# Transformer layer: causal rotary attention, output projection, gated int8-weight FFN, normalisation

A Trainium2 kernel in raw Bass, and a series of changes to it. Each change is traced through the code, then its result is given.

The kernel walks 64 batch-head pairs as a software pipeline. In one `run(n, ...)` of eight slots it scores head n, finishes the attention of head n-1, projects and rotates Q and K of head n+1, splits the weights of head n+2 and makes V for the next pair. Values are held as a float32r high part, written by the scalar engine (ACT), and a low part, subtracted by the vector engine or by gpsimd (Pool); SP and ACT issue the loads, and the tensor engine (PE) works in PSUM banks `S`, `TP`, `O` and `PJ`. Every engine executes the same `sequence_timelines`, and only semaphores order one engine against another; helpers such as `n_four`, `n_step` and `n_v` compute the counts to wait for from n. From the last head's run on, eight row groups pass through normalisation, the gated FFN and a second normalisation.

## The inputs

The reference program's inputs, by name, type and shape:

~~~text
L0_attn_x: float32 [4, 1024, 256]
L0_attn_Wq: float32 [256, 2048]
L0_attn_bq: float32 [2048]
L0_attn_Wk: float32 [256, 2048]
L0_attn_bk: float32 [2048]
L0_attn_Wv: float32 [256, 2048]
L0_attn_bv: float32 [2048]
L0_attn_Wo: float32 [2048, 256]
L0_attn_bo: float32 [256]
L0_ffn_w_gate: int8 [256, 1024]
L0_ffn_w_up: int8 [256, 1024]
L0_ffn_w_down: int8 [1024, 256]
L0_ffn_s_gate: float32 [1024]
L0_ffn_s_up: float32 [1024]
L0_ffn_s_down: float32 [256]
~~~

## The kernel

This version passes the check below. Parts that the changes do not touch are left out, as marked.

~~~python
import numpy as np
import concourse.bass as bass
from concourse import mybir
F32, F32R, BF16, I8 = mybir.dt.float32, mybir.dt.float32r, mybir.dt.bfloat16, mybir.dt.int8
ACT, ALU, AX = mybir.ActivationFunctionType, mybir.AluOpType, mybir.AxisListType
B, N, DIM = 4, 1024, 256
H, D = 16, 128
P = 128
KT = DIM // P
NT = N // P
GQ = 512
TPG = GQ // P
HEADS = B * H
PAIRS = HEADS // 2
INTER = 1024
JT = INTER // P
FG = B * N // GQ
SCALE = D ** -0.5
EPS = 1e-5
MASKED = -1e38
WQKV = 3 * KT * P
def layer(nc, x_rows, x_cols, w_heads, bias_qk, bias_v, wo_heads, bias_o, wg8, wu8, wd8, s_gate, s_up,
          s_down, rope_cos, rope_sin, ident_in, mask_in, out):
    def sb(name, shape, dt=F32):
        return nc.alloc_sbuf_tensor(name, shape, dt)
    def pb(name, cols):
        return nc.alloc_psum_tensor(name, [P, cols], F32)
    def sem(name):
        return nc.alloc_semaphore(name)
    recip_d = nc.dram_tensor("recip_d", (2, GQ), F32).ap()
    attn_d = nc.dram_tensor("attn_d", (B, P, NT, DIM), F32).ap()
# ... lines 32 to 36 left out
    W = [sb(f"W{s}", [P, 2, 2, KT, P], F32R) for s in "AB"]
    WV = sb("WV", [P, 2, KT, 2, P], F32R)
    WO = sb("WO", [P, 2, 2, DIM], F32R)
    QK = [sb(f"QK{s}", [P, 2, 2, N], F32R) for s in "AB"]
    V = [sb(f"V{s}", [P, 2, NT, 2 * P], F32R) for s in "AB"]
    OT = [sb(f"OT{s}", [P, 2, N], F32R) for s in "AB"]
    prob_at = [[P * sum(TPG * g + z + 1 for z in range(i)) for i in range(TPG + 1)] for g in range(2)]
    prob = [sb(f"prob{g}", [P, prob_at[g][TPG]]) for g in range(2)]
    PT = sb("PT", [P, 2, 2, GQ], F32R)
# ... lines 46 to 48 left out
    proj = sb("proj", [P, 2, GQ])
    swap = sb("swap", [P, 2, GQ])
    rot = sb("rot", [P, 4, GQ])
    norm_o = sb("norm_o", [P, 2, GQ])
    recip_b = sb("recip_b", [P, 2, GQ])
# ... lines 54 to 73 left out
    S = [pb("S0", N), pb("S1", N)]
    TP = [pb("TP0", GQ), pb("TP1", GQ)]
    O = pb("O", GQ)
    PJ = pb("PJ", GQ)
# ... lines 78 to 87 left out
    exped, pt_hi, chunk_sb, rot_hi, v_hi, o_hi = (
        sem(n) for n in ("exped", "pt_hi", "chunk_sb", "rot_hi", "v_hi", "o_hi"))
    maxed, pt_lo, cos_done, rot_done, v_lo, o_norm, recip_ok, added = (
        sem(n) for n in ("maxed", "pt_lo", "cos_done", "rot_done", "v_lo", "o_norm", "recip_ok", "added"))
    bias_at, bias_o_at, o_biased = sem("bias_at"), sem("bias_o_at"), sem("o_biased")
    sin_done, rot_lo, o_lo = (sem(n) for n in ("sin_done", "rot_lo", "o_lo"))
    swapped = [sem("swapped0"), sem("swapped1")]
    recip_out = sem("recip_out")
    recip_in = [sem("recip_in0"), sem("recip_in1")]
    def n_scored(n, s):
        return 8 * n + (s + 1)
    def score_view(a, s):
        if s == TPG:
            return a.rearrange("p (b c) -> p b c", b=2)[:, :, 0:(s + 1) * P // 2]
        return a[:, 0:(s + 1) * P]
    def row_view(a, s):
        return a.rearrange("p (b c) -> p b c", b=2) if s == TPG else a
    def n_step(n, k):
        return 12 * n + (k + 1 - 8)
    def n_four(m, c):
        return 4 * m + (c + 1)
    def n_w(m, q):
        return 2 * m + (q + 1)
    def n_pair(n, par):
        return n + 2 if par == 0 else n + 1
    def n_v(n, par, i):
        return 2 * n_pair(n, par) + (i + 1)
    def n_v_all(head, par):
        return 2 * head + (4 if par == 0 else 2)
    def makes_v(n):
        return not (isinstance(n, int) and n >= HEADS - 2)
    def v_group(n, par, s):
        if isinstance(n, int) and n < 0:
            return s - 4 if s >= 4 else None
        return {4: 2 * par, 6: 2 * par + 1}.get(s) if makes_v(n) else None
    def n_x(b, half):
        return b * 2 + (half + 1)
    def qk_part(w):
        return w[:, 0:2 * KT * P].rearrange("p (q t c) -> p q t c", q=2, t=KT)
    def v_part(w):
        return w[:, :, 2 * KT * P:].rearrange("h p (t c) -> p h t c", t=KT)
    def by_head(part):
        return WV[:, part, :, :, :].rearrange("p t h c -> p h t c")
    def half_resid(b):
        return resid[:, bass.ds((b & 1) * NT, NT), :]
    def halves(a, part, half):
        return (a if part is None else a[:, part])[:, :, half * GQ:(half + 1) * GQ]
    def n_group(n, g):
        return 2 * n + (g + 1)
    def n_made(n, i):
        return 2 * (n - 2) + (i + 1)
    def n_added(n, i):
        return 2 * (n - 2) + (4 + i + 1)
    def wait(e, s, value):
        if not (isinstance(value, int) and value <= 0):
            e.wait_ge(s, value)
    def n_has(n, project):
        return project and not (isinstance(n, int) and n + 2 >= HEADS)
    def w_piece(n, s):
        return s - (4 if isinstance(n, int) and n < 0 else 2)
    def output_of(n, par, s, out_proj):
        if not out_proj:
            return None
        if par == 0:
            slots = {2: 0, 3: 1, 6: 2, 7: 3} if isinstance(n, int) and n == HEADS else {2: 0, 3: 1}
        else:
            slots = {1: 2, 2: 3}
        return (n - par, slots[s]) if s in slots else None
    def output_bank(s):
        return S[(s + 1) % 2][:, GQ:]
    def step(k):
        g, j = (1, k) if k < 8 else (0, k - 8)
        return g, j, max(0, j - TPG * g) * P
    def sequence_timelines(e, run):
        def four(first, next_x=None):
            run(first, 0, 0, True, True, True, True)
            run(first + 1, 1, 0, True, True, True, True)
            run(first + 2, 0, 1, True, True, True, True, next_x)
            run(first + 3, 1, 1, True, True, True, True, next_x)
        run(-1, 1, 1, False, False, True, False)
        run(0, 0, 0, True, False, True, False)
        run(1, 1, 0, True, True, True, False)
        run(2, 0, 1, True, True, True, True)
        run(3, 1, 1, True, True, True, True)
        with e.Fori(1, H // 4 - 1) as it:
            four(it * 4)
        with e.Fori(0, B - 1) as b:
            four(b * H + (H - 4), b + 1)
            with e.Fori(1, H // 4) as it:
                four(b * H + it * 4 + (H - 4))
        run(HEADS - 4, 0, 0, True, True, True, True)
        run(HEADS - 3, 1, 0, True, True, True, True)
        run(HEADS - 2, 0, 1, True, True, True, True)
        run(HEADS - 1, 1, 1, True, True, False, True)
        run(HEADS, 0, 0, False, True, False, True)
    free_v = [V[0][:, a, :, :].rearrange("p t d -> p (t d)") for a in range(2)]
    ffn_w = [xT[:, a, :, :].rearrange("p t n -> p (t n)") for a in range(2)] + [free_v[0]]
    x1T = [t.rearrange("p (a t q) -> p a t q", a=2, t=KT)
           for t in (free_v[1], OT[0][:, :, :].rearrange("p a n -> p (a n)"))]
    fuse = [q[:, :, :, :].rearrange("p a b n -> p (a b n)").rearrange("p (a j q) -> p a j q", a=2, q=GQ)
            for q in QK]
    fuse_f, silu = proj, swap
    down_s = norm_o[:, :, :].rearrange("p b (t c) -> p b t c", c=DIM)
    down_psum = [x[:, :].rearrange("p (t c) -> p t c", c=DIM) for x in (O, PJ)]
    x1 = rot[:, :, 0:DIM]
    w8_in, w_ready, half_in, x1_in = (sem(n) for n in ("w8_in", "w_ready", "half_in", "x1_in"))
    summed, measured, averaged, eps_in, powed = (
        [sem(f"{n}{w}") for w in (1, 2)] for n in ("summed", "measured", "averaged", "eps_in", "powed"))
    x1_done, y_done, out_done = (sem(n) for n in ("x1_done", "y_done", "out_done"))
    normalised = (x1_done, y_done)
    xt_up, xt_hi, xt_lo, gate_up, silued, fused, fuse_hi, fuse_lo, downed, down_read = (
        sem(n) for n in ("xt_up", "xt_hi", "xt_lo", "gate_up", "silued", "fused", "fuse_hi", "fuse_lo", "downed",
                         "down_read"))
    DOWN_AFTER = {0: [-2], 1: [-1], 2: [], 3: [0, 1], 4: [2], 5: [3], 6: [4], 7: [5]}
    late_rows = [p[:, 0:tiles * DIM].rearrange("p (t c) -> p t c", c=DIM) for p, tiles in ((prob[1], 12), (prob[0], 4))]
    def rows(g, t, count=1):
        if g < 2:
            held = resid[:, g * TPG + t:g * TPG + t + count, :]
        elif g < 5:
            held = late_rows[0][:, (g - 2) * TPG + t:(g - 2) * TPG + t + count, :]
        elif g == 5:
            held = late_rows[1][:, t:t + count, :]
        else:
            held = resid[:, (g - 4) * TPG + t:(g - 4) * TPG + t + count, :]
        return held.rearrange("p a c -> p (a c)")
    def groups(run):
        for g in range(FG):
            run(g, g % 2, g == 0, g < FG - 1)
    with nc.Block() as block:
        @block.sync
        def _(sp):
            for half, loaded in ((0, x_first), (1, x_in)):
                sp.dma_start(halves(x_raw, None, half), x_cols[0][:, :, half * GQ:(half + 1) * GQ].rearrange(
                    "t p n -> p t n")).then_inc(loaded, 16)
            for dst, src in ((bqk[:, :, :], bias_qk), (cos_t[:, :], rope_cos), (sin_t[:, :], rope_sin),
                             (ident[:, :], ident_in), (rot[:, 0, 0:P], mask_in), (bv_t[:, :], bias_v),
                             (sg_t[:, 0, :], s_gate), (sg_t[:, 1, :], s_up),
                             (bo_b[:, :], bias_o.to_broadcast([P, DIM])),
                             (sd_b[:, :], s_down.to_broadcast([P, DIM]))):
                sp.dma_start(dst, src).then_inc(consts_in, 16)
            def run(n, par, vb, own, prev, project, out_proj, next_x=None):
                for s in range(8):
                    if project and s < 4:
                        m, c = n + 1, s
                        sp.wait_ge(chunk_sb, n_four(m, c))
                        for lo, hi in ((0, D // 2), (D // 2, 0)):
                            sp.dma_start(swap[lo:lo + D // 2, c % 2, :],
                                         proj[hi:hi + D // 2, c % 2, :]).then_inc(swapped[c % 2], 16)
                    if isinstance(n, int) and n == 0 and s == 6:
                        for b in range(2):
                            sp.dma_start(resid[:, b * NT:(b + 1) * NT, :], x_rows[b]).then_inc(resid_in, 16)
                    if isinstance(n, int) and n == HEADS - 2 and s == 0:
                        sp.wait_ge(x_lo, n_x(B - 1, 1))
                        for i, src in enumerate((wg8, wu8, wd8)):
                            sp.dma_start(w32[:, i, :], src).then_inc(w8_in, 16)
                    if prev and s in (1, 2):
                        reciprocals(n - 1, 1, s == 1)
                    if own and s in (4, 5):
                        reciprocals(n, 0, s == 4)
                    if s == 0 and par == 0 and next_x is not None:
                        sp.wait_ge(x_lo, n_x(next_x - 1, 1))
                        sp.dma_start(x_raw[:, :, :], x_cols[bass.ds(next_x, 1)].rearrange("b t p n -> p (b t) n")
                                     ).then_inc(x_in, 16)
            def reciprocals(n, g, out_part):
                if out_part:
                    sp.wait_ge(recip_ok, n_group(n, g))
                    sp.dma_start(recip_d[g].rearrange("(p t) -> p t", p=P), recip[:, g, :]
                                 ).then_inc(recip_out, 16)
                else:
                    sp.wait_ge(recip_out, 16 * n_group(n, g))
                    sp.dma_start(recip_b[:, g, :], recip_d[g:g + 1, :].to_broadcast([P, GQ])
                                 ).then_inc(recip_in[g], 16)
# ... lines 260 to 268 left out
            sp.wait_ge(out_done, 16 * FG)
        @block.gpsimd
        def _(pool):
            def run(n, par, vb, own, prev, project, out_proj, next_x=None):
                m = n + 1
                for s in range(8):
                    if isinstance(n, int) and n == HEADS - 1 and s == 2:
                        inverse_root(0, 0)
                    if prev and par == 0 and s == 0:
                        pool.wait_ge(WO_hi, n >> 1)
                        nc.gpsimd.tensor_tensor(WO[:, :, 1, :], wo_raw[:, :, :], WO[:, :, 0, :].bitcast(F32),
                                                ALU.subtract).then_inc(WO_lo, 1)
                    if prev and s in (1, 7):
                        g = s // 4
                        q, o = (1 - par) , slice(g * GQ, (g + 1) * GQ)
                        pool.wait_ge(o_hi, n_group(n - 1, g))
                        nc.gpsimd.tensor_tensor(norm_o[:, g, :], norm_o[:, g, :],
                                                bias_o_m[:, q:q + 1].to_broadcast([P, GQ]),
                                                ALU.add).then_inc(o_biased, 1)
                        pool.wait_ge(o_biased, n_group(n - 1, g))
                        nc.gpsimd.tensor_tensor(OT[q][:, 1, o], norm_o[:, g, :], OT[q][:, 0, o].bitcast(F32),
                                                ALU.subtract).then_inc(o_lo, 1)
                    if project and 1 <= s < 5:
                        c = s - 1
                        pool.wait_ge(swapped[c % 2], 32 * (2 * m + (c // 2 + 1)))
                        half = slice((c // 2) * GQ, (c // 2 + 1) * GQ)
                        nc.gpsimd.tensor_tensor(swap[:, c % 2, :], swap[:, c % 2, :], sin_t[:, half],
                                                ALU.mult).then_inc(sin_done, 1)
                    if next_x is not None and par == 0 and s in (2, 5):
                        half = s // 4
                        pool.wait_ge(x_hi, n_x(next_x, half))
                        nc.gpsimd.tensor_tensor(halves(xT, 1, half), halves(x_raw, None, half),
                                                halves(xT, 0, half).bitcast(F32), ALU.subtract).then_inc(x_lo, 1)
                    if project and 3 <= s < 7:
                        c = s - 3
                        pool.wait_ge(rot_hi, n_four(m, c))
                        half = slice((c // 2) * GQ, (c // 2 + 1) * GQ)
                        q = QK[1 - par]
                        nc.gpsimd.tensor_tensor(q[:, c % 2, 1, half], rot[:, c, :],
                                                q[:, c % 2, 0, half].bitcast(F32),
                                                ALU.subtract).then_inc(rot_lo, 1)
                    if n_has(n, project) and w_piece(n, s) in range(2):
                        w_low(n + 2, par, w_piece(n, s))
                    if par == 0 and s == 1 and own and makes_v(n):
                        pool.wait_ge(wv_hi, (n >> 1) + 2)
                        nc.gpsimd.tensor_tensor(by_head(1), wv_raw[:, :, :, :], by_head(0).bitcast(F32),
                                                ALU.subtract).then_inc(wv_lo, 1)
            def w_low(m, buf, q):
                pool.wait_ge(w_hi, n_w(m, q))
                nc.gpsimd.tensor_tensor(W[buf][:, q, 1, :, :], w_raw[:, q, :, :],
                                        W[buf][:, q, 0, :, :].bitcast(F32), ALU.subtract).then_inc(w_lo, 1)
            pool.wait_ge(consts_in, 16 * 10)
            pool.wait_ge(w_lo, 2)
            pool.wait_ge(wv_lo, 1)
            pool.wait_ge(x_lo, 2)
            nc.gpsimd.memset(minus_half[:, :], -0.5).then_inc(half_in, 1)
            pool.wait_ge(half_in, 1)
            def inverse_root(w, g):
                pool.wait_ge(eps_in[w], g + 1)
                wait(pool, normalised[w], TPG * g)
                nc.gpsimd.tensor_tensor(rstd[:, w, :], var_eps[:, w, :], minus_half[:, :], ALU.pow
                                        ).then_inc(powed[w], 1)
            sequence_timelines(pool, run)
            def group(g, par, first, more):
                for j in range(JT):
                    pool.wait_ge(fuse_hi, 8 * g + (j + 1))
                    nc.gpsimd.tensor_tensor(fuse[j % 2][:, 1, j // 2, :], fuse_f[:, j % 2, :],
                                            fuse[j % 2][:, 0, j // 2, :].bitcast(F32),
                                            ALU.subtract).then_inc(fuse_lo, 1)
                    if more and j == 1:
                        inverse_root(0, g + 1)
                    if not first and j == 4:
                        inverse_root(1, g - 1)
            groups(group)
            inverse_root(1, FG - 1)
        @block.scalar
        def _(act):
            copy = lambda o, i: nc.scalar.activation(o, i, ACT.Copy)
            act.dma_start(w_raw[:, :, :, :], qk_part(w_heads[0])).then_inc(W_in, 16)
            act.dma_start(wv_raw[:, :, :, :], v_part(w_heads[0:2])).then_inc(WV_in, 16)
            def x_high(b, half):
                if isinstance(b, int) and half == 0:
                    act.wait_ge(x_first, 16)
                else:
                    act.wait_ge(x_in, b * 16 + 16)
                copy(halves(xT, 0, half), halves(x_raw, None, half)).then_inc(x_hi, 1)
            def w_high(m, buf, q):
                act.wait_ge(W_in, 16 * (m + 1))
                copy(W[buf][:, q, 0, :, :].rearrange("p t c -> p (t c)"),
                     w_raw[:, q, :, :].rearrange("p t c -> p (t c)")).then_inc(w_hi, 1)
            def head_column(m):
                return slice(m % H, m % H + 1) if isinstance(m, int) else bass.ds(m & (H - 1), 1)
            def projection_bias(m, buf):
                nc.scalar.copy(bias_m[:, buf, :], bqk[:, :, head_column(m)].rearrange("p b h -> p (b h)")
                               ).then_inc(bias_at, 1)
            def load_w(m):
                act.wait_ge(w_lo, n_w(m - 1, 1))
                src = w_heads[m % H] if isinstance(m, int) else \
                    w_heads[bass.ds(m & (H - 1), 1), :, :].rearrange("b p n -> (b p) n")
                act.dma_start(w_raw[:, :, :, :], qk_part(src)).then_inc(W_in, 16)
            def wv_high(pair):
                act.wait_ge(WV_in, 16 * (pair + 1))
                wait(act, v_made, 4 * pair)
                copy(by_head(0), wv_raw[:, :, :, :]).then_inc(wv_hi, 1)
            def load_wv(n):
                act.wait_ge(wv_lo, (n >> 1) + 2)
                src = w_heads[(n + 4) % H:(n + 4) % H + 2] if isinstance(n, int) else \
                    w_heads.rearrange("(a h) p n -> a h p n", h=2)[bass.ds(((n >> 1) + 2) & (H // 2 - 1), 1)
                                                                   ].rearrange("a h p n -> (a h) p n")
                act.dma_start(wv_raw[:, :, :, :], v_part(src)).then_inc(WV_in, 16)
# ... lines 379 to 386 left out
            projection_bias(0, 0)
            def run(n, par, vb, own, prev, project, out_proj, next_x=None):
                m, nxt = n + 1, 1 - par
                for s in range(8):
                    if s < 4:
                        if own:
                            softmax(n, s)
                        if project:
                            chunk_out(m, nxt, s)
                        if isinstance(n, int) and n == HEADS - 1:
                            ffn_weights(s)
                        if prev:
                            probs_hi(n, 2 * s)
                            probs_hi(n, 2 * s + 1)
                    if next_x is not None and par == 0 and s in (2, 5):
                        act.wait_ge(chunked, n_four(m, s // 4 * 2 + 1))
                        x_high(next_x, s // 4)
                    if s >= 4 and own:
# ... lines 405 to 407 left out
                    i = v_group(n, par, s)
                    if i is not None:
                        act.wait_ge(v_made, n_v(n, par, i))
                        if par == 0:
                            wait(act, attended, n_step(n, 7))
                        copy(V[1 - vb][:, 0, 2 * i:2 * i + 2, :], v_psum).then_inc(v_hi, 1)
                    if isinstance(n, int) and n == HEADS and s == 4:
                        for t in range(TPG):
                            fixed_x1(0, t)
                    if prev and s in (0, 4):
# ... lines 418 to 420 left out
                        act.wait_ge(bias_o_at, n)
                        if not isinstance(n, int) or n > 2:
                            act.wait_ge(added, n_added(n, -1) if par == 0 else n_added(n - 1, 2 * g + 1))
                        nc.scalar.activation(OT[nxt][:, 0, o], norm_o[:, g, :], ACT.Identity,
# ... lines 425 to 428 left out
                    if project and 3 <= s < 7:
                        c = s - 3
                        half = slice((c // 2) * GQ, (c // 2 + 1) * GQ)
                        act.wait_ge(rot_done, n_four(m, c))
                        copy(QK[nxt][:, c % 2, 0, half], rot[:, c, :]).then_inc(rot_hi, 1)
                    if n_has(n, project) and w_piece(n, s) in range(2):
                        w_high(n + 2, par, w_piece(n, s))
# ... lines 436 to 470 left out
            def probs_hi(n, k):
                g, j, c0 = step(k)
                act.wait_ge(transposed, n_step(n, k))
                wait(act, attended, n_step(n, k) - 2)
                copy(PT[:, k % 2, 0, c0:], TP[k % 2][:, c0:]).then_inc(pt_hi, 1)
            def softmax(n, s):
                g, i, cols = s // TPG, s % TPG, (s + 1) * P
                act.wait_ge(maxed, n_scored(n, s))
                wait(act, recip_ok, n_group(n - 1, g))
                row = prob[g][:, prob_at[g][i]:prob_at[g][i] + cols]
                nc.scalar.activation(row, row, ACT.Exp, bias=neg_max[:, s:s + 1], scale=-1.0,
                                     accum_out=row_sum[:, s:s + 1]).then_inc(exped, 1)
            def chunk_out(m, m_par, c):
                act.wait_ge(chunked, n_four(m, c))
                act.wait_ge(bias_at, m + 1)
                wait(act, rot_done, n_four(m, c) - 2)
                nc.scalar.activation(proj[:, c % 2, :], S[c % 2][:, GQ:], ACT.Identity,
                                     bias=bias_m[:, m_par, c % 2:c % 2 + 1],
                                     scale=SCALE if c % 2 == 0 else 1.0).then_inc(chunk_sb, 1)
            def ffn_weights(piece):
                i, cols = piece // 2, slice((piece % 2) * INTER, (piece % 2 + 1) * INTER)
                act.wait_ge(w8_in, 48)
                act.wait_ge(chunked, n_four(HEADS - 1, 3))
                copy(ffn_w[i][:, cols], w8[:, i, cols]).then_inc(w_ready, 1)
            def fixed_x1(g, t):
                act.wait_ge(x1_done, TPG * g + (t + 1))
                wait(act, xt_up, 2 * g)
                copy(x1[:, t, :], rows(g, t)).then_inc(x1_in, 1)
            def x1T_high(g, par, t):
                act.wait_ge(xt_up, KT * g + (t + 1))
                copy(x1T[par][:, 0, t, :], TP[t][:, :]).then_inc(xt_hi, 1)
# ... lines 502 to 517 left out
            groups(group)
        @block.vector
        def _(dve):
            sub = lambda o, a, b: nc.vector.tensor_tensor(o, a, b, ALU.subtract)
            dve.wait_ge(w_hi, 1)
            sub(W[0][:, 0, 1, :, :], w_raw[:, 0, :, :], W[0][:, 0, 0, :, :].bitcast(F32)).then_inc(w_lo, 1)
            for half in range(2):
                dve.wait_ge(x_hi, half + 1)
                sub(halves(xT, 1, half), halves(x_raw, None, half), halves(xT, 0, half).bitcast(F32)
                    ).then_inc(x_lo, 1)
                if half == 0:
                    dve.wait_ge(w_hi, 2)
                    sub(W[0][:, 1, 1, :, :], w_raw[:, 1, :, :], W[0][:, 1, 0, :, :].bitcast(F32)).then_inc(w_lo, 1)
                    dve.wait_ge(wv_hi, 1)
                    sub(by_head(1), wv_raw[:, :, :, :], by_head(0).bitcast(F32)).then_inc(wv_lo, 1)
            dve.wait_ge(consts_in, 16 * 10)
            nc.vector.tensor_scalar(bqk[:, 0, :], bqk[:, 0, :], SCALE, None, ALU.mult).then_inc(consts_ready, 1)
            nc.vector.memset(mask_row[:, 0:N - P], 0.0).then_inc(consts_ready, 1)
            nc.vector.tensor_copy(mask_row[:, N - P:], rot[:, 0, 0:P]).then_inc(consts_ready, 1)
            nc.vector.memset(zeros[:, :], 0.0).then_inc(consts_ready, 1)
            dve.wait_ge(consts_ready, 4)
            def run(n, par, vb, own, prev, project, out_proj, next_x=None):
                m, nxt = n + 1, 1 - par
                for s in range(8):
                    if isinstance(n, int) and n == 1 and s == 7:
                        dve.wait_ge(resid_in, 16 * 2)
                        nc.vector.memset(stats[:, 0, 0, :], 0.0).then_inc(added, 4)
                    if isinstance(n, int) and n == HEADS - 1:
                        if s == 0:
                            dve.wait_ge(attn_in, 16)
                            first_sums(0)
                        if s == 1:
                            moments(0, 0)
                        if s == 3:
                            normalise(0, 0)
                        if s == 5:
                            ffn_down_weights()
                    if isinstance(n, int) and n == HEADS and s == 5:
                        x1T_low(0, 0)
                    if own:
                        dve.wait_ge(scored, n_scored(n, s))
                        masked_scores(n, s)
                    if prev and s in (0, 4):
                        g = s // 4
                        dve.wait_ge(attended, n_step(n - 1, 11) if g == 0 else n_step(n, 7))
                        dve.wait_ge(recip_in[g], 16 * n)
                        wait(dve, o_lo, n_group(n - 1, g) - 2)
                        by_tile = lambda x: x.rearrange("d (t p) -> d t p", p=P)
                        nc.vector.tensor_tensor(by_tile(norm_o[:, g, :]), by_tile(O[:, :]),
                                                recip_b[:, g, :].rearrange("d (p t) -> d t p", p=P),
                                                ALU.mult).then_inc(o_norm, 1)
                    if s >= 4 and own:
                        probs_lo(n, s + 4)
                    i = v_group(n, par, s)
                    if i is not None:
                        dve.wait_ge(v_hi, n_v(n, par, i))
                        tiles = slice(2 * i, 2 * i + 2)
                        sub(V[1 - vb][:, 1, tiles, :], v_psum, V[1 - vb][:, 0, tiles, :].bitcast(F32)).then_inc(v_lo, 1)
                    if project and 2 <= s < 6:
                        c = s - 2
                        dve.wait_ge(sin_done, n_four(m, c))
                        dve.wait_ge(cos_done, n_four(m, c))
                        nc.vector.tensor_tensor(rot[:, c, :], rot[:, c, :], swap[:, c % 2, :],
                                                ALU.add).then_inc(rot_done, 1)
                    done = output_of(n, par, s, out_proj)
                    if done:
                        add_output(s, *done)
                    if s < 4 and prev:
                        probs_lo(n, 2 * s)
                    if s < 3 and project:
                        rotate_cos(s, m)
                    if s < 4 and prev:
                        probs_lo(n, 2 * s + 1)
                    if s == 3 and project:
                        rotate_cos(s, m)
                    if own and s == 4:
                        reciprocal(n, 0)
                    if prev and s == 0:
                        reciprocal(n - 1, 1)
            def masked_scores(n, s):
                g, i, cols = s // TPG, s % TPG, (s + 1) * P
                wait(dve, transposed, n_step(n, 7) if g else n_step(n - 1, 11))
                wait(dve, exped, n_scored(n - 1, s))
                dve.nop(nofuse=True)
                nc.vector.tensor_tensor_reduce(row_view(prob[g][:, prob_at[g][i]:prob_at[g][i] + cols], s),
                                               score_view(S[s % 2], s), row_view(mask_row[:, N - cols:], s),
                                               -1.0, -MASKED, ALU.add, ALU.min,
                                               neg_max[:, s:s + 1]).then_inc(maxed, 1)
            def probs_lo(n, k):
                g, j, c0 = step(k)
                dve.wait_ge(pt_hi, n_step(n, k))
                sub(PT[:, k % 2, 1, c0:], TP[k % 2][:, c0:],
                    PT[:, k % 2, 0, c0:].bitcast(F32)).then_inc(pt_lo, 1)
            def add_output(s, n, i):
                dve.wait_ge(wo_made, n_made(n, i))
                dve.wait_ge(added, n_added(n, -1))
                if isinstance(n, int):
                    at = ((n - 2) // H % 2) * NT + 2 * i
                    into = resid[:, at:at + 2, :]
                else:
                    into = resid[:, bass.ds((((n - 2) >> 4) & 1) * NT + 2 * i, 2), :]
                if i == 0:
                    dve.wait_ge(resid_in, (((n - 2) >> 4) + 2) * 16)
                into = into.rearrange("p a c -> p (a c)")
                nc.vector.tensor_tensor(into, into, output_bank(s), ALU.add).then_inc(added, 1)
            def rotate_cos(c, m):
                half = slice((c // 2) * GQ, (c // 2 + 1) * GQ)
                dve.wait_ge(chunk_sb, n_four(m, c))
                wait(dve, rot_lo, n_four(m - 1, c))
                nc.vector.tensor_tensor(rot[:, c, :], proj[:, c % 2, :], cos_t[:, half],
                                        ALU.mult).then_inc(cos_done, 1)
            def reciprocal(n, g):
                dve.wait_ge(exped, n_scored(n, 4 * g + 3))
                wait(dve, recip_out, 16 * (n_group(n, g) - 2))
                nc.vector.reciprocal(recip[:, g, :], row_sum[:, 4 * g:4 * g + 4]).then_inc(recip_ok, 1)
            def ffn_down_weights():
                dve.wait_ge(w8_in, 48)
                dve.wait_ge(attended, n_step(HEADS - 1, 7))
                nc.vector.tensor_copy(ffn_w[2], w8[:, 2, :]).then_inc(w_ready, 1)
            def by_two(x):
                return x.unsqueeze(1).to_broadcast([P, 2, DIM])
            def moments(w, g):
                for t in range(TPG):
                    dve.wait_ge(summed[w], 2 * g + (t // 2 + 1))
                    wait(dve, averaged[w], TPG * g)
                    dve.nop(nofuse=True)
                    nc.vector.bn_stats(stats[:, w, t, :], rows(g, t)).then_inc(measured[w], 1)
                for t in range(TPG):
                    dve.wait_ge(measured[w], TPG * g + (t + 1))
                    wait(dve, normalised[w], TPG * g)
                    dve.nop(nofuse=True)
                    nc.vector.bn_aggr(mv[:, w, t, :], stats[:, w, t, :]).then_inc(averaged[w], 1)
                dve.wait_ge(averaged[w], TPG * g + TPG)
                wait(dve, powed[w], g)
                nc.vector.tensor_scalar(var_eps[:, w, :], mv[:, w, :, 1], EPS, None, ALU.add).then_inc(eps_in[w], 1)
            def normalise(w, g):
                dve.wait_ge(powed[w], g + 1)
                for t in range(TPG):
                    nc.vector.tensor_scalar(rows(g, t), rows(g, t), mv[:, w, t, 0:1], rstd[:, w, t:t + 1],
                                            ALU.subtract, ALU.mult).then_inc(normalised[w], 1)
            def first_sums(g):
                if g == 2:
                    dve.wait_ge(late_in, 48)
                if g == FG - 2:
                    dve.wait_ge(added, n_added(HEADS, 3))
                for pair in range(2):
                    two = rows(g, 2 * pair, 2)
                    nc.vector.tensor_tensor(two.rearrange("p (a c) -> p a c", a=2), two.rearrange(
                        "p (a c) -> p a c", a=2), by_two(bo_b[:, :]), ALU.add).then_inc(summed[0], 1)
            def down_scaled(g):
                for pair in range(2):
                    dve.wait_ge(downed, 8 * g + JT)
                    dve.wait_ge(summed[1], 2 * g)
                    nc.vector.tensor_tensor(down_s[:, pair, :, :], down_psum[pair], by_two(sd_b[:, :]),
                                            ALU.mult).then_inc(down_read, 1)
            def second_sums(g):
                for pair in range(2):
                    two = rows(g, 2 * pair, 2)
                    dve.wait_ge(down_read, 2 * g + (pair + 1))
                    dve.wait_ge(x1_done, TPG * g + TPG)
                    nc.vector.tensor_tensor(two, two, down_s[:, pair, :, :].rearrange("p t c -> p (t c)"),
                                            ALU.add).then_inc(summed[1], 1)
            def x1T_low(g, par):
                for t in range(KT):
                    dve.wait_ge(xt_hi, KT * g + (t + 1))
                    sub(x1T[par][:, 1, t, :], TP[t][:, :], x1T[par][:, 0, t, :].bitcast(F32)).then_inc(xt_lo, 1)
# ... lines 684 to 713 left out
        def _(pe):
            mm = nc.tensor.matmul
            def run(n, par, vb, own, prev, project, out_proj, next_x=None):
                m, nxt = n + 1, 1 - par
                def scores(s):
                    q, k = QK[par][:, 0], QK[par][:, 1]
                    pe.wait_ge(rot_lo, n_four(n, 1 if s < 4 else 3))
                    wait(pe, maxed, n_scored(n, s) - 2)
                    if s >= 4:
                        wait(pe, chunk_sb, n_four(m, s % 2 + 2) if project else 0)
                    output_read(s)
                    cols = (s + 1) * P
# ... lines 726 to 733 left out
                def transposes(k):
                    g, j, c0 = step(k)
                    pe.wait_ge(exped, n_scored(n, 3) if g == 0 else n_scored(n - 1, 7))
                    wait(pe, pt_lo, n_step(n, k) - 2)
                    for i in range(c0 // P, TPG):
                        last = nc.tensor.transpose(TP[k % 2][:, i * P:(i + 1) * P],
                                                   prob[g][:, prob_at[g][i] + j * P:prob_at[g][i] + (j + 1) * P],
                                                   ident[:, :])
                    last.then_inc(transposed, 1)
# ... lines 743 to 755 left out
                def chunk(c):
# ... lines 757 to 762 left out
                    if c >= 2:
                        pe.wait_ge(chunk_sb, n_four(m, c) - 2)
                    output_read(c)
                    for i, (pw, px) in enumerate(((0, 0), (0, 1), (1, 0))):
# ... lines 767 to 783 left out
                def output_read(s):
                    before = output_of(n, par, s - 1, out_proj)
                    if before:
                        pe.wait_ge(added, n_added(*before))
                def output(s, nn, i):
# ... lines 789 to 791 left out
                    if project:
                        pe.wait_ge(chunk_sb, n_four(m, s - 1))
                    pe.wait_ge(added, n_added(nn, i - 1))
                    for tile in range(2):
# ... lines 796 to 833 left out
            def x1_transposes(g):
                pe.wait_ge(x1_in, g * TPG + TPG)
                wait(pe, xt_lo, 2 * g)
                for t in range(KT):
                    for i in range(TPG):
                        last = nc.tensor.transpose(TP[t][:, i * P:(i + 1) * P], x1[:, i, t * P:(t + 1) * P],
                                                   ident[:, :])
                    last.then_inc(xt_up, 1)
# ... lines 842 to 844 left out
            def down(g, j):
                pe.wait_ge(fuse_lo, 8 * g + (j + 1))
                if j == 0:
                    wait(pe, down_read, 2 * g)
                    for bank in (O, PJ):
                        mm(bank[:, :], zeros[:, 0:P], zeros[:, :], start=True, stop=False)
                for i in range(TPG):
                    for part in range(2):
                        last = mm(down_psum[i // 2][:, i % 2, :], fuse[j % 2][:, part, j // 2, i * P:(i + 1) * P],
                                  ffn_w[2].rearrange("p (j c) -> p j c", j=JT)[:, j, :],
                                  start=False, stop=j == JT - 1 and part == 1 and i % 2 == 1)
                last.then_inc(downed, 1)
# ... lines 857 to 879 left out
def rope_tables():
    inv = (1.0 / 10000.0 ** (np.arange(0, D, 2, dtype=np.float32) / np.float32(D))).astype(np.float32)
    f = (np.arange(N, dtype=np.float32)[:, None] * inv[None, :]).astype(np.float32)
    f = np.concatenate([f, f], axis=1).T.astype(np.float64)
    sign = np.where(np.arange(D) < D // 2, -1.0, 1.0)[:, None]
    return np.cos(f).astype(np.float32), (sign * np.sin(f)).astype(np.float32)
def kernel(**inputs):
# ... lines 887 to 891 left out
    def heads(w):
        return w.reshape(KT, P, H, P).transpose(2, 1, 0, 3)
    def words(w):
        return np.ascontiguousarray(w.transpose(1, 0, 2)).reshape(P, -1).view(np.int32)
# ... lines 896 to 917 left out
    for name, v in arrays.items():
        v = np.ascontiguousarray(v)
        feed[f"in_{name}"] = v
        args[name] = nc.dram_tensor(f"in_{name}", v.shape, mybir.dt.from_np(v.dtype), kind="ExternalInput").ap()
    args["out"] = nc.dram_tensor("out", (B * N, DIM), F32, kind="ExternalOutput").ap()
# ... lines 923 to 926 left out
~~~

## The check

Each version is built for the chip and then run in the instruction-level simulator with its race detector on. The run must end, and the outputs must be finite and agree with the reference within bounds. A version can fail by a data race (a PSUM bank conflict among them), a semaphore race, a deadlock, NaN or inf, wrong values, a read of memory that it has not written, or a refusal by the build. The simulator fills memory that was never written with NaN and refuses most reads of bytes that still belong to an earlier tile.

## Change 1, to the kernel above

~~~diff
--- before.py
+++ after.py
@@ -169,11 +169,11 @@
         run(1, 1, 0, True, True, True, False)
         run(2, 0, 1, True, True, True, True)
         run(3, 1, 1, True, True, True, True)
-        with e.Fori(1, H // 4 - 1) as it:
+        for it in range(1, H // 4 - 1):
             four(it * 4)
-        with e.Fori(0, B - 1) as b:
+        for b in range(0, B - 1):
             four(b * H + (H - 4), b + 1)
-            with e.Fori(1, H // 4) as it:
+            for it in range(1, H // 4):
                 four(b * H + it * 4 + (H - 4))
         run(HEADS - 4, 0, 0, True, True, True, True)
         run(HEADS - 3, 1, 0, True, True, True, True)
@@ -294,6 +294,10 @@
                         half = slice((c // 2) * GQ, (c // 2 + 1) * GQ)
                         nc.gpsimd.tensor_tensor(swap[:, c % 2, :], swap[:, c % 2, :], sin_t[:, half],
                                                 ALU.mult).then_inc(sin_done, 1)
+                        pool.wait_ge(sin_done, n_four(m, c))
+                        pool.wait_ge(cos_done, n_four(m, c))
+                        nc.gpsimd.tensor_tensor(rot[:, c, :], rot[:, c, :], swap[:, c % 2, :],
+                                                ALU.add).then_inc(rot_done, 1)
                     if next_x is not None and par == 0 and s in (2, 5):
                         half = s // 4
                         pool.wait_ge(x_hi, n_x(next_x, half))
~~~

The change replaces the `Fori` loops of `sequence_timelines` with Python loops and adds on gpsimd a rotary add into `rot`, leaving the vector engine's in place. Two things are to be checked: whether `x_high`, now given integer `next_x`, waits for the load that fills `x_raw`, and whether each chunk of `rot` receives `swap` exactly once with `rot_done` matching `n_four`.

With Python loops, `four(b * H + (H - 4), b + 1)` passes `next_x` = 1, 2, 3 as integers. `if isinstance(b, int) and half == 0:` then selects `act.wait_ge(x_first, 16)`, a count that batch 0 already reached, so the half-0 copies of later batches do not wait for the loads that take `x_in` to 32, 48 and 64. That is a fault, but its first instance lies in run 14.

`run(-1, ...)` projects m = 0. In slot 1 Pool adds `swap[:, 0, :]` into `rot[:, 0, :]` after waiting for `sin_done` and `cos_done` at `n_four(0, 0)` = 1. In slot 2 the vector engine issues the same add after the same two waits. `sin_done` at 1 covers Pool's multiply, not the add queued behind it, and the vector engine waits for no `rot_done`. It therefore reads and rewrites `rot[:, 0, :]` unordered against Pool's write: `swap` is added twice, or one update is lost. `rot_done` also rises twice per chunk where `n_four` counts one. The collision on `rot` in run -1 comes long before run 14.

Verdict: it fails with a data race.

Result: the version failed with a data race.

~~~text
RaceCondition: Single-core race (core 0)
READ(rot) without proper synchronization with prior op WRITE(rot) which is Pool instruction #8, but this READ is only synchronized with Pool instructions through #7.
Prior Instruction I-1389 :  PL TensorTensor wait:S[cos_done]>=1 out=[dt.float32@rot_set:[[2048, 128], [1, 512]]] in=[dt.float32@rot_set:[[2048, 128], [1, 512]], dt.float32@swap_set:[[1024, 128], [1, 512]]] op=AluOpType.add  update:S[rot_done]++1
Current Instruction I-11905 : DVE TensorTensor wait:S[cos_done]>=1 out=[dt.float32@rot_set:[[2048, 128], [1, 512]]] in=[dt.float32@rot_set:[[2048, 128], [1, 512]], dt.float32@swap_set:[[1024, 128], [1, 512]]] op=AluOpType.add  update:S[rot_done]++1
~~~

## Change 2, to the kernel above

~~~diff
--- before.py
+++ after.py
@@ -294,6 +294,10 @@
                         half = slice((c // 2) * GQ, (c // 2 + 1) * GQ)
                         nc.gpsimd.tensor_tensor(swap[:, c % 2, :], swap[:, c % 2, :], sin_t[:, half],
                                                 ALU.mult).then_inc(sin_done, 1)
+                        pool.wait_ge(sin_done, n_four(m, c))
+                        pool.wait_ge(cos_done, n_four(m, c))
+                        nc.gpsimd.tensor_tensor(rot[:, c, :], rot[:, c, :], swap[:, c % 2, :],
+                                                ALU.add).then_inc(rot_done, 1)
                     if next_x is not None and par == 0 and s in (2, 5):
                         half = s // 4
                         pool.wait_ge(x_hi, n_x(next_x, half))
@@ -573,12 +577,6 @@
                         dve.wait_ge(v_hi, n_v(n, par, i))
                         tiles = slice(2 * i, 2 * i + 2)
                         sub(V[1 - vb][:, 1, tiles, :], v_psum, V[1 - vb][:, 0, tiles, :].bitcast(F32)).then_inc(v_lo, 1)
-                    if project and 2 <= s < 6:
-                        c = s - 2
-                        dve.wait_ge(sin_done, n_four(m, c))
-                        dve.wait_ge(cos_done, n_four(m, c))
-                        nc.vector.tensor_tensor(rot[:, c, :], rot[:, c, :], swap[:, c % 2, :],
-                                                ALU.add).then_inc(rot_done, 1)
                     done = output_of(n, par, s, out_proj)
                     if done:
                         add_output(s, *done)
~~~

The change moves the rotary add of `swap` into `rot` from the vector engine to gpsimd, directly after the `sin_t` multiply. Two things are to be checked: whether gpsimd's waits on `sin_done` and `cos_done` order the add after both products without a cycle among the engines, and whether `rot_done` still protects `swap`, `proj` and `rot` from being overwritten before the add has finished.

For chunk c Pool multiplies and adds in slot c+1. `sin_done` rises once per chunk, so `n_four(m, c)` = 4m+c+1 names this chunk's product; the wait orders the add after that product without resting on Pool's instruction order, which the Trainium skill's GPSIMD reference says is no barrier between the cores. `cos_done` comes from `rotate_cos` in vector slot c, which needs `chunk_sb` from ACT slot c and `rot_lo` of head m-1, raised by Pool in the preceding run. ACT's `chunk_out` needs `rot_done` at `n_four(m, c) - 2`: Pool slots 1 and 2 for c = 2 and 3, the preceding run for c = 0 and 1. Pool waits on vector slot c, that on ACT slot c, that on Pool slot c-1: the chain only runs backward.

`rot_done` still rises once per chunk. When `chunk_out` overwrites `proj[:, c % 2, :]`, the add of chunk c-2 has finished, and it followed both readers through `cos_done` and `swapped`. SP refills `swap[c % 2]` only after the `chunk_sb` behind that same wait. `rotate_cos` rewrites `rot[:, c, :]` after `rot_lo`, which follows `rot_hi`, which follows `rot_done`. All three buffers stay protected.

Verdict: it passes the check.

Result: the version passed the check.

## Change 3, on top of change 2

~~~diff
--- before.py
+++ after.py
@@ -119,7 +119,7 @@
     def v_group(n, par, s):
         if isinstance(n, int) and n < 0:
             return s - 4 if s >= 4 else None
-        return {4: 2 * par, 6: 2 * par + 1}.get(s) if makes_v(n) else None
+        return {5: 2 * par, 7: 2 * par + 1}.get(s) if makes_v(n) else None
     def n_x(b, half):
         return b * 2 + (half + 1)
     def qk_part(w):
@@ -169,11 +169,11 @@
         run(1, 1, 0, True, True, True, False)
         run(2, 0, 1, True, True, True, True)
         run(3, 1, 1, True, True, True, True)
-        with e.Fori(1, H // 4 - 1) as it:
+        for it in range(1, H // 4 - 1):
             four(it * 4)
-        with e.Fori(0, B - 1) as b:
+        for b in range(0, B - 1):
             four(b * H + (H - 4), b + 1)
-            with e.Fori(1, H // 4) as it:
+            for it in range(1, H // 4):
                 four(b * H + it * 4 + (H - 4))
         run(HEADS - 4, 0, 0, True, True, True, True)
         run(HEADS - 3, 1, 0, True, True, True, True)
~~~

The change moves the looped heads' V groups to slots 5 and 7 and replaces the `Fori` loops of `sequence_timelines` with Python loops. Two things are to be checked: whether the V groups' waits on `v_made`, `v_hi` and `v_lo` stay ordered and free of a cycle, and whether `x_high`, given integer `next_x`, waits for the load that fills `x_raw`.

For an even head n the groups keep the order 0, 1 and then 2, 3 in head n+1, so `n_v` still gives 2n+5 to 2n+8. In slots 5 and 7 ACT waits for `v_made` at that value and raises `v_hi`; the vector engine waits for the same `v_hi` and raises `v_lo`. The last group stands in slot 7 of run n+1, ahead of the next pair's first step, k = 8, in slot 4 of run n+2. These waits stay ordered.

`four(b * H + (H - 4), b + 1)` with b = 0 now hands the integer 1 to run 14. In its slot 0 SP finds `x_lo` at 2 and starts the load of all of `x_raw` that takes `x_in` from 16 to 32. In slot 2 ACT calls `x_high` with b = 1 and half 0. `if isinstance(b, int) and half == 0:` is true, so it waits for `x_first` at 16, which batch 0's first half supplied. The wait on `chunked` before it counts PE work, not this load. ACT reads half 0 of `x_raw` while the DMA may still be writing it; only half 1, in slot 5, waits for 32.

Verdict: it fails with a data race.

Result: the version failed with a data race.

~~~text
RaceCondition: Single-core race (core 0)
READ(x_raw) without proper synchronization with prior op WRITE(x_raw) that updates x_in to 32, but this READ only waited on x_in >= 16. The prior op is SDMA packets on HWDGE queue of SP (qSPDynamicHW) engines 0,1,2,3,4,5,6,7,8,9,10,11,12,13,14,15 (#190 on engine 0).
Prior Instruction I-358 :  SP DMACopy wait:S[x_lo]>=2 out=[dt.float32@x_raw_set:[[2048, 128], [1024, 2], [1, 1024]]] in=[dt.float32@in_x_cols_set+262144:[[1024, 128], [131072, 2], [1, 1024]]] queue=qSPDynamicHW mode=Copy oob_is_err=True cce_op=AluOpType.bypass single_packet=False ant_dge_precooked=True  update:S[x_in]+=16
[cut]
~~~

## Change 4, to the kernel above

~~~diff
--- before.py
+++ after.py
@@ -294,6 +294,10 @@
                         half = slice((c // 2) * GQ, (c // 2 + 1) * GQ)
                         nc.gpsimd.tensor_tensor(swap[:, c % 2, :], swap[:, c % 2, :], sin_t[:, half],
                                                 ALU.mult).then_inc(sin_done, 1)
+                        pool.wait_ge(sin_done, n_four(m, c))
+                        pool.wait_ge(cos_done, n_four(m, c))
+                        nc.gpsimd.tensor_tensor(rot[:, c, :], rot[:, c, :], swap[:, c % 2, :],
+                                                ALU.add).then_inc(rot_done, 1)
                     if next_x is not None and par == 0 and s in (2, 5):
                         half = s // 4
                         pool.wait_ge(x_hi, n_x(next_x, half))
~~~

The change adds on gpsimd, after the `sin_t` multiply, an add of `swap` into `rot` that increments `rot_done`, and leaves the vector engine's code as it was. Two things are to be checked: whether each chunk of `rot` receives `swap` exactly once with its accesses ordered across engines, and whether the `n_four` waits on `rot_done` match the number of increments per chunk.

Chunk 0 of head 0 is projected in `run(-1, ...)`, where m = 0 and `n_four(0, 0)` = 1. In slot 1 Pool multiplies `swap[:, 0, :]` by `sin_t`, raises `sin_done` to 1, waits for `sin_done` and `cos_done` at 1, and adds into `rot[:, 0, :]`. In slot 2 the vector engine still waits for the same two counts and issues the same add, with `rot[:, c, :]` as input and output. `sin_done` at 1 tells it that Pool's multiply has finished; Pool's add comes after that increment and reports only through `rot_done`, for which the vector engine does not wait. Its read of `rot[:, 0, :]` is thus unordered against Pool's write, and on a chip `swap` goes in twice or one update is lost.

`rot_done` now rises twice per chunk, eight times per head, while `n_four` advances by four. ACT's `act.wait_ge(rot_done, n_four(m, c))` can then be met with an add still outstanding. That second fault comes later: the two adds stand in slots 1 and 2, and ACT's copy of chunk 0 of `rot` in slot 3.

Verdict: it fails with a data race.

Result: the version failed with a data race.

~~~text
RaceCondition: Single-core race (core 0)
READ(rot) without proper synchronization with prior op WRITE(rot) which is Pool instruction #8, but this READ is only synchronized with Pool instructions through #7.
Prior Instruction I-824 :  PL TensorTensor wait:S[cos_done]>=1 out=[dt.float32@rot_set:[[2048, 128], [1, 512]]] in=[dt.float32@rot_set:[[2048, 128], [1, 512]], dt.float32@swap_set:[[1024, 128], [1, 512]]] op=AluOpType.add  update:S[rot_done]++1
Current Instruction I-6234 : DVE TensorTensor wait:S[cos_done]>=1 out=[dt.float32@rot_set:[[2048, 128], [1, 512]]] in=[dt.float32@rot_set:[[2048, 128], [1, 512]], dt.float32@swap_set:[[1024, 128], [1, 512]]] op=AluOpType.add  update:S[rot_done]++1
~~~
